# A change to a kernel

A Trainium2 kernel in Tile for eight cores. Each change is traced through the code before it is run; then its result is given, and at the end why.

## The inputs

From the reference program:

~~~python
kernel_name = 'mk_decoder_postln_d1_seqx_r4_678064'
~~~

The reference program's inputs, by name, type and shape, before any split over the cores:

~~~text
x: bfloat16 [16, 100, 512]
ctx_2048: bfloat16 [16, 361, 512]
mask_1xSxS2_ff0: bfloat16 [1, 100, 361]
L0_attn_w_q: bfloat16 [512, 512]
L0_attn_w_k: bfloat16 [512, 512]
L0_attn_w_v: bfloat16 [512, 512]
L0_attn_w_o: bfloat16 [512, 512]
L0_xattn_Wq: bfloat16 [512, 2048]
L0_xattn_bq: bfloat16 [2048]
L0_xattn_Wk: bfloat16 [512, 512]
L0_xattn_bk: bfloat16 [512]
L0_xattn_Wv: bfloat16 [512, 512]
L0_xattn_bv: bfloat16 [512]
L0_xattn_Wo: bfloat16 [2048, 512]
L0_xattn_qn_w: bfloat16 [128]
L0_xattn_kn_w: bfloat16 [128]
L0_ffn_router_w: bfloat16 [512, 8]
L0_ffn_router_b: bfloat16 [8]
L0_ffn_expert_w: bfloat16 [8, 512, 512]
L0_ffn_expert_b: bfloat16 [8, 512]
L0_ffn_proj_w: bfloat16 [512, 512]
L0_ffn_proj_b: bfloat16 [512]
L0_ffn_norm_w: bfloat16 [512]
~~~

## The kernel

This version passes the check below.

~~~python
import concourse.tile as tile
from concourse import mybir
F32 = mybir.dt.float32
BF = mybir.dt.bfloat16
ACT = mybir.ActivationFunctionType
OP = mybir.AluOpType
AX = mybir.AxisListType
S = 100
E = 361
D = 512
NH = 16
NB = 2
T = NB * S
ETILES = [(0, 121), (121, 120), (241, 120)]
def input_shard_spec():
    ax = ("core_a", "core_b", "hbm")
    return {"x": (ax, None, None), "ctx_2048": (ax, None, None)}
def kernel(tc, ins, outs):
    nc = tc.nc
    out = outs[0]
    with nc.allow_low_precision(reason="bf16 matmul operands"), \
            tc.sbuf_pool(name="const", bufs=1) as cp, \
            tc.sbuf_pool(name="wts", bufs=1) as wp, \
            tc.sbuf_pool(name="act", bufs=1) as ap, \
            tc.sbuf_pool(name="work", bufs=2) as wk, \
            tc.psum_pool(name="ps", bufs=2) as ps:
        def pmm(shape=(128, 512), dt=F32):
            return ps.tile(list(shape), dt, tag="mm", name="pmm")
        def psc(shape, dt=F32):
            return ps.tile(list(shape), dt, tag="sc", name="psc")
        def ppt(shape, dt=F32):
            return ps.tile(list(shape), dt, tag="pt", name="ppt")
        def pac(shape, dt=F32):
            return ps.tile(list(shape), dt, tag="ac", name="pac")
        x_sb = ap.tile([S, NB, D], BF, name="x_sb")
        nc.sync.dma_start(out=x_sb[:], in_=ins["x"].rearrange("b s d -> s b d"))
        wT = {}
        for n in ("w_q", "w_k", "w_v"):
            t = wp.tile([128, 4, D], BF, name=n + "T", tag=n[0:3] + "T")
            nc.sync.dma_start_transpose(out=t[:], in_=ins["L0_attn_" + n][:, :])
            wT[n] = t
        ctx_sb = ap.tile([121, NB, 3, D], BF, name="ctx_sb")
        for b in range(NB):
            for j, (e0, en) in enumerate(ETILES):
                nc.sync.dma_start(out=ctx_sb[:en, b, j, :], in_=ins["ctx_2048"][b, e0:e0 + en, :])
        wk_sb = wp.tile([128, 4, D], BF, name="wk_sb", tag="wk_sb")
        nc.sync.dma_start(out=wk_sb[:], in_=ins["L0_xattn_Wk"].rearrange("(c p) n -> p c n", p=128))
        wv_sb = wp.tile([128, 4, D], BF, name="wv_sb", tag="wv_sb")
        nc.sync.dma_start(out=wv_sb[:], in_=ins["L0_xattn_Wv"].rearrange("(c p) n -> p c n", p=128))
        t = wp.tile([128, 4, D], BF, name="w_oT", tag="w_oT")
        nc.sync.dma_start_transpose(out=t[:], in_=ins["L0_attn_w_o"][:, :])
        wT["w_o"] = t
        prm = cp.tile([64, 128], BF, name="prm")
        nc.gpsimd.memset(prm[:], 0.0)
        rows = 0
        prow = {}
        for n, r in (("L0_xattn_bq", 16), ("L0_xattn_bk", 4), ("L0_xattn_bv", 4), ("L0_xattn_qn_w", 1), ("L0_xattn_kn_w", 1)):
            nc.gpsimd.dma_start(out=prm[rows:rows + r, :], in_=ins[n].rearrange("(r p) -> r p", p=128))
            prow[n] = rows
            rows += r
        nc.gpsimd.dma_start(out=prm[rows:rows + 32, :], in_=ins["L0_ffn_expert_b"].rearrange("e (r p) -> (e r) p", p=128))
        prow["expert_b"] = rows
        mask_bf = cp.tile([S, E], BF, name="mask_bf")
        nc.gpsimd.dma_start(out=mask_bf[:], in_=ins["mask_1xSxS2_ff0"][0, :, :])
        rw_bf = cp.tile([128, 4, 8], BF, name="rw_bf")
        nc.gpsimd.dma_start(out=rw_bf[:], in_=ins["L0_ffn_router_w"].rearrange("(c p) e -> p c e", p=128))
        rb_bf = cp.tile([1, 8], BF, name="rb_bf")
        nc.gpsimd.dma_start(out=rb_bf[:], in_=ins["L0_ffn_router_b"][:].unsqueeze(0))
        pb_bf = cp.tile([1, D], BF, name="pb_bf")
        nc.gpsimd.dma_start(out=pb_bf[:], in_=ins["L0_ffn_proj_b"][:].unsqueeze(0))
        nw_bf = cp.tile([S, D], BF, name="nw_bf")
        nc.gpsimd.dma_start(out=nw_bf[:], in_=ins["L0_ffn_norm_w"][:].partition_broadcast(S))
        wq_sb = wp.tile([128, 4, 2048], BF, name="wq_sb", tag="wq_sb")
        for c in range(4):
            nc.sync.dma_start(out=wq_sb[:, c, :], in_=ins["L0_xattn_Wq"][c * 128:(c + 1) * 128, :])
        wo_sb = wp.tile([128, 16, D], BF, name="wo_sb")
        wo_v = ins["L0_xattn_Wo"].rearrange("(c p) n -> p c n", p=128)
        for c in range(4):
            nc.sync.dma_start(out=wo_sb[:, 4 * c:4 * c + 4, :], in_=wo_v[:, 4 * c:4 * c + 4, :])
        ew_sb = []
        for e in range(8):
            t = wp.tile([128, 4, D], BF, name=f"ew{e}", tag=("ew0", "ew1", "w_qT", "w_kT", "w_vT", "wk_sb", "wv_sb", "w_oT")[e])
            nc.sync.dma_start(out=t[:], in_=ins["L0_ffn_expert_w"][e].rearrange("(c p) n -> p c n", p=128))
            ew_sb.append(t)
        pw_sb = wp.tile([128, 4, D], BF, name="pw_sb")
        nc.sync.dma_start(out=pw_sb[:], in_=ins["L0_ffn_proj_w"].rearrange("(c p) n -> p c n", p=128))
        idf = cp.tile([128, 128], F32, name="idf")
        nc.gpsimd.memset(idf[:], 0.0)
        nc.gpsimd.affine_select(out=idf[:], in_=idf[:], compare_op=OP.not_equal, fill=1.0, base=0,
                                pattern=[[-1, 128]], channel_multiplier=1)
        idb = cp.tile([128, 128], BF, name="idb")
        nc.vector.tensor_copy(idb[:], idf[:])
        caus = cp.tile([S, 4, S], BF, name="caus")
        nc.gpsimd.memset(caus[:], 0.0)
        nc.gpsimd.affine_select(out=caus[:], in_=caus[:], compare_op=OP.is_ge, fill=-1e30, base=0,
                                pattern=[[0, 4], [-1, S]], channel_multiplier=1)
        onesd = cp.tile([128, 128], BF, name="onesd")
        nc.vector.memset(onesd[:], 1.0 / 128.0)
        ones = cp.tile([1, 128], BF, name="ones")
        nc.vector.memset(ones[:], 1.0)
        eps6 = cp.tile([128, 1], F32, name="eps6")
        nc.vector.memset(eps6[:], 1e-6)
        eps5 = cp.tile([128, 1], F32, name="eps5")
        nc.vector.memset(eps5[:], 1e-5)
        rw_f = cp.tile([128, 4, 8], F32, name="rw_f")
        nc.vector.tensor_copy(rw_f[:], rw_bf[:])
        pp = ppt([128, 64], BF)
        nc.tensor.transpose(pp[:], prm[:], idb[:64, :64])
        prmT = cp.tile([128, 64], F32, name="prmT")
        nc.vector.tensor_copy(prmT[:], pp[:])
        bq = prmT[:, prow["L0_xattn_bq"]:prow["L0_xattn_bq"] + 16]
        bk = prmT[:, prow["L0_xattn_bk"]:prow["L0_xattn_bk"] + 4]
        bv = prmT[:, prow["L0_xattn_bv"]:prow["L0_xattn_bv"] + 4]
        eb = prmT[:, prow["expert_b"]:prow["expert_b"] + 32]
        gqk = cp.tile([128, 1], F32, name="gqk")
        nc.vector.scalar_tensor_tensor(out=gqk[:], in0=prmT[:, 24:25], scalar=float(128 ** -0.5),
                                       in1=prmT[:, 25:26], op0=OP.mult, op1=OP.mult)
        flip = [0]
        def evac(o, i):
            flip[0] ^= 1
            if flip[0]:
                nc.vector.tensor_copy(o, i)
            else:
                nc.scalar.copy(o, i)
        xT = ap.tile([128, 4, T], BF, name="xT")
        for b in range(NB):
            p = ppt([128, 4, S], BF)
            for c in range(4):
                nc.tensor.transpose(p[:, c, :], x_sb[:, b, c * 128:(c + 1) * 128], idb[:S, :S])
            evac(xT[:, :, b * S:(b + 1) * S], p[:])
        qT = ap.tile([128, 4, T], BF, name="qT")
        kT = ap.tile([128, 4, T], BF, name="kT")
        for dst, w in ((qT, wT["w_q"]), (kT, wT["w_k"])):
            for m2 in range(2):
                p = pmm((128, 2, T))
                for m1 in range(2):
                    m = 2 * m2 + m1
                    for c in range(4):
                        nc.tensor.matmul(p[:, m1, :], w[:, c, m * 128:(m + 1) * 128], xT[:, c, :],
                                         start=(c == 0), stop=(c == 3))
                if dst is qT:
                    nc.scalar.mul(dst[:, 2 * m2:2 * m2 + 2, :], p[:], float(32 ** -0.5))
                else:
                    nc.vector.tensor_copy(dst[:, 2 * m2:2 * m2 + 2, :], p[:])
        va = ap.tile([S, NB, NH, 33], BF, name="va")
        nc.gpsimd.memset(va[:], 1.0)
        for b in range(NB):
            p = pmm((S, NH, 32))
            for c in range(4):
                nc.tensor.matmul(p[:].rearrange("s h d -> s (h d)"), xT[:, c, b * S:(b + 1) * S], wT["w_v"][:, c, :],
                                 start=(c == 0), stop=(c == 3))
            evac(va[:, b, :, 0:32], p[:])
        cT = ap.tile([128, 4, NB, E], BF, name="cT")
        for b in range(NB):
            for j, (e0, en) in enumerate(ETILES):
                p = ppt([128, 4, 122], BF)
                for c in range(4):
                    nc.tensor.transpose(p[:, c, :en], ctx_sb[:en, b, j, c * 128:(c + 1) * 128], idb[:en, :en])
                evac(cT[:, :, b, e0:e0 + en], p[:, :, :en])
        oT = ap.tile([128, 4, T], BF, name="oT")
        x1 = []
        x1T = ap.tile([128, 4, T], BF, name="x1T")
        def layernorm_stats(r, eps):
            st = wk.tile([S, 6], F32, name="st")
            nc.vector.bn_stats(st[:], r)
            mv = wk.tile([S, 2], F32, name="mv")
            nc.vector.bn_aggr(mv[:], st[:])
            l = wk.tile([S, 1], F32, name="lnv")
            nc.scalar.activation(l[:], mv[:, 1:2], ACT.Ln, bias=eps[:S, :])
            rs = wk.tile([S, 1], F32, name="rsd")
            nc.scalar.activation(rs[:], l[:], ACT.Exp, scale=-0.5)
            return mv, rs
        for b in range(NB):
            bs = slice(b * S, (b + 1) * S)
            po = [pac([S, 8, 33]) for _ in range(2)]
            for g in range(4):
                p = psc([S, 4, S])
                nc.tensor.matmul(p[:].rearrange("q h k -> q (h k)"), idb[:S, :S], caus[:].rearrange("q h k -> q (h k)"),
                                 start=True, stop=False, skip_group_check=True)
                rp = slice(32 * g, 32 * g + 32)
                for c in range(4):
                    nc.tensor.matmul(p[:, c, :], qT[rp, c, bs], kT[rp, c, bs], start=False, stop=(c == 3),
                                     skip_group_check=True)
                mx = wk.tile([S, 4], F32, name="mx")
                nc.vector.tensor_reduce(mx[:], p[:], axis=AX.X, op=OP.max)
                t = wk.tile([S, 4, S], BF, name="tsub")
                nc.vector.tensor_tensor(t[:], p[:], mx[:].unsqueeze(2).to_broadcast([S, 4, S]), op=OP.subtract)
                pe = wk.tile([S, 4, S], BF, name="pexp")
                nc.scalar.activation(pe[:], t[:], ACT.Exp)
                pt = ppt([S, 4, S], BF)
                for c in range(4):
                    nc.tensor.transpose(pt[:, c, :], pe[:, c, :], idb[:S, :S])
                pts = wk.tile([S, 4, S], BF, name="pts")
                evac(pts[:], pt[:])
                for c in range(4):
                    h = 4 * c + g
                    nc.tensor.matmul(po[h // 8][:, h % 8, :], pts[:, c, :], va[:, b, h, :], start=True, stop=True,
                                     skip_group_check=True)
            o_sb = wk.tile([S, NH, 32], BF, name="o_sb")
            for hf in range(2):
                rs = wk.tile([S, 8, 1], F32, name="rs8")
                nc.vector.reciprocal(rs[:], po[hf][:, :, 32:33])
                nc.vector.tensor_tensor(o_sb[:, 8 * hf:8 * hf + 8, :], po[hf][:, :, 0:32],
                                        rs[:].to_broadcast([S, 8, 32]), op=OP.mult)
            p = ppt([128, 4, S], BF)
            for c in range(4):
                nc.tensor.transpose(p[:, c, :], o_sb[:].rearrange("s h d -> s (h d)")[:, c * 128:(c + 1) * 128], idb[:S, :S])
            evac(oT[:, :, bs], p[:])
            p = pmm((S, D))
            for c in range(4):
                nc.tensor.matmul(p[:], oT[:, c, bs], wT["w_o"][:, c, :], start=(c == 0), stop=(c == 3))
            r = wk.tile([S, D], F32, name="r")
            nc.vector.tensor_tensor(r[:], p[:], x_sb[:, b, :], op=OP.add)
            mv, rs = layernorm_stats(r[:], eps5)
            xb = wk.tile([S, D], BF, name="xb")
            nc.vector.tensor_scalar(xb[:], r[:], mv[:, 0:1], rs[:], op0=OP.subtract, op1=OP.mult)
            xf = ap.tile([S, D], F32, name=f"x1f{b}")
            nc.gpsimd.tensor_scalar(xf[:], r[:], mv[:, 0:1], rs[:], op0=OP.subtract, op1=OP.mult)
            x1.append(xf)
            p = ppt([128, 4, S], BF)
            for c in range(4):
                nc.tensor.transpose(p[:, c, :], xb[:, c * 128:(c + 1) * 128], idb[:S, :S])
            evac(x1T[:, :, bs], p[:])
        kxT = ap.tile([128, 4, NB, E], BF, name="kxT")
        v_sb = ap.tile([121, NB, 3, D], BF, name="v_sb")
        for b in range(NB):
            for g in range(4):
                p = pmm((128, E))
                for c in range(4):
                    nc.tensor.matmul(p[:], wk_sb[:, c, g * 128:(g + 1) * 128], cT[:, c, b, :], start=(c == 0), stop=(c == 3))
                kr = wk.tile([128, E], BF, name="kr")
                nc.vector.tensor_scalar(kr[:], p[:], bk[:, g:g + 1], None, op0=OP.add)
                sq = wk.tile([128, E], BF, name="ksq")
                nc.scalar.activation(sq[:], p[:], ACT.Square, bias=bk[:, g:g + 1])
                p2 = pmm((128, E))
                nc.tensor.matmul(p2[:], onesd[:], sq[:], start=True, stop=True)
                ln = wk.tile([128, E], F32, name="kln")
                nc.scalar.activation(ln[:], p2[:], ACT.Ln, bias=eps6[:])
                rk = wk.tile([128, E], BF, name="krs")
                nc.scalar.activation(rk[:], ln[:], ACT.Exp, scale=-0.5)
                nc.vector.tensor_tensor(kxT[:, g, b, :], kr[:], rk[:], op=OP.mult)
            for j, (e0, en) in enumerate(ETILES):
                p = pmm((121, D))
                for c in range(4):
                    nc.tensor.matmul(p[:en, :], cT[:, c, b, e0:e0 + en], wv_sb[:, c, :], start=(c == 0), stop=(c == 3))
                evac(v_sb[:en, b, j, :], p[:en, :])
        qxT = ap.tile([128, NH, T], BF, name="qxT")
        for h2 in range(8):
            p = pmm((128, 2, T))
            for hh in range(2):
                h = 2 * h2 + hh
                for c in range(4):
                    nc.tensor.matmul(p[:, hh, :], wq_sb[:, c, h * 128:(h + 1) * 128], x1T[:, c, :], start=(c == 0), stop=(c == 3))
            qr = wk.tile([128, 2, T], BF, name="qr")
            sq = wk.tile([128, 2, T], BF, name="qsq")
            for hh in range(2):
                h = 2 * h2 + hh
                nc.vector.tensor_scalar(qr[:, hh, :], p[:, hh, :], bq[:, h:h + 1], gqk[:], op0=OP.add, op1=OP.mult)
                nc.scalar.activation(sq[:, hh, :], p[:, hh, :], ACT.Square, bias=bq[:, h:h + 1])
            p2 = pmm((128, 2, T))
            nc.tensor.matmul(p2[:].rearrange("p a t -> p (a t)"), onesd[:], sq[:].rearrange("p a t -> p (a t)"), start=True, stop=True)
            ln = wk.tile([128, 2, T], F32, name="qln")
            nc.scalar.activation(ln[:], p2[:], ACT.Ln, bias=eps6[:])
            rq = wk.tile([128, 2, T], BF, name="qrs")
            nc.scalar.activation(rq[:], ln[:], ACT.Exp, scale=-0.5)
            nc.vector.tensor_tensor(qxT[:, 2 * h2:2 * h2 + 2, :], qr[:], rq[:], op=OP.mult)
        oxT = ap.tile([128, NH, T], BF, name="oxT")
        x2 = []
        x2T = ap.tile([128, 4, T], BF, name="x2T")
        wbc = ap.tile([128, 8, T], BF, name="wbc")
        for b in range(NB):
            bs = slice(b * S, (b + 1) * S)
            for g in range(4):
                P4 = []
                sm = wk.tile([S, 4], F32, name="sm")
                for hh in range(4):
                    h = 4 * g + hh
                    p = psc([S, E])
                    nc.tensor.matmul(p[:], qxT[:, h, bs], kxT[:, g, b, :], start=True, stop=True)
                    tt = wk.tile([S, E], F32, name="tt")
                    nm = wk.tile([S, 1], F32, name="nm")
                    nc.vector.tensor_tensor_reduce(tt[:], p[:], mask_bf[:], scale=-1.0, scalar=3e38, op0=OP.add,
                                                   op1=OP.min, accum_out=nm[:])
                    pe = wk.tile([S, E], BF, name="pe", bufs=8)
                    nc.scalar.activation(pe[:], tt[:], ACT.Exp, bias=nm[:], scale=-1.0, accum_out=sm[:, hh:hh + 1])
                    P4.append(pe)
                rs = wk.tile([S, 4], F32, name="rs4")
                nc.vector.reciprocal(rs[:], sm[:])
                dg = wk.tile([S, 4, S], BF, name="dg")
                for hh in range(4):
                    nc.vector.tensor_scalar(dg[:, hh, :], idb[:S, :S], rs[:, hh:hh + 1], None, op0=OP.mult)
                po = pac([128, 4 * S])
                for j, (e0, en) in enumerate(ETILES):
                    pt = ppt([121, 4, S])
                    for hh in range(4):
                        nc.tensor.matmul(pt[:en, hh, :], P4[hh][:, e0:e0 + en], dg[:, hh, :], start=True, stop=True,
                                         skip_group_check=True)
                    pts = wk.tile([121, 4, S], BF, name="ptx")
                    evac(pts[:en], pt[:en])
                    nc.tensor.matmul(po[:], v_sb[:en, b, j, g * 128:(g + 1) * 128], pts[:en].rearrange("e h q -> e (h q)"),
                                     start=(j == 0), stop=(j == 2))
                nc.scalar.activation(oxT[:, 4 * g:4 * g + 4, bs], po[:].rearrange("p (h q) -> p h q", h=4), ACT.Identity,
                                     bias=bv[:, g:g + 1])
            p = pmm((S, D))
            for h in range(NH):
                nc.tensor.matmul(p[:], oxT[:, h, bs], wo_sb[:, h, :], start=(h == 0), stop=(h == NH - 1))
            r = wk.tile([S, D], F32, name="r")
            nc.vector.tensor_tensor(r[:], p[:], x1[b][:], op=OP.add)
            mv, rs = layernorm_stats(r[:], eps5)
            xf = ap.tile([S, D], F32, name=f"x2f{b}")
            nc.vector.tensor_scalar(xf[:], r[:], mv[:, 0:1], rs[:], op0=OP.subtract, op1=OP.mult)
            x2.append(xf)
            p = ppt([128, 4, S], F32)
            for c in range(4):
                nc.tensor.transpose(p[:, c, :], xf[:, c * 128:(c + 1) * 128], idf[:S, :S])
            nc.vector.tensor_copy(x2T[:, :, bs], p[:])
            x2Tf = wk.tile([128, 4, S], F32, name="x2Tf")
            nc.scalar.copy(x2Tf[:], p[:])
            pl = ppt([S, 8])
            for c in range(4):
                nc.tensor.matmul(pl[:], x2Tf[:, c, :], rw_f[:, c, :], start=(c == 0), stop=False)
            nc.tensor.matmul(pl[:], ones[:, :S], rb_bf[:], start=False, stop=True)
            lg = wk.tile([S, 8], F32, name="lg")
            nc.vector.tensor_copy(lg[:], pl[:])
            m8 = wk.tile([S, 8], F32, name="m8")
            nc.vector.max(m8[:], lg[:])
            nm = wk.tile([S, 1], F32, name="nm1")
            nc.vector.tensor_scalar(nm[:], m8[:, 0:1], -1.0, None, op0=OP.mult)
            ex = wk.tile([S, 8], F32, name="ex")
            nc.scalar.activation(ex[:], lg[:], ACT.Exp, bias=nm[:])
            sel = wk.tile([S, 8], F32, name="sel")
            ss = wk.tile([S, 1], F32, name="ss")
            nc.vector.scalar_tensor_tensor(out=sel[:], in0=lg[:], scalar=m8[:, 1:2], in1=ex[:], op0=OP.is_ge, op1=OP.mult,
                                           accum_out=ss[:])
            rr = wk.tile([S, 1], F32, name="rr")
            nc.vector.reciprocal(rr[:], ss[:])
            wb = wk.tile([S, 8], F32, name="wb")
            nc.vector.tensor_scalar(wb[:], sel[:], rr[:], None, op0=OP.mult)
            wx = wk.tile([S, 8, 128], BF, name="wx")
            nc.vector.tensor_copy(wx[:], wb[:].unsqueeze(2).to_broadcast([S, 8, 128]))
            for hf in range(2):
                p = ppt([128, 4, S])
                for e in range(4):
                    nc.tensor.matmul(p[:, e, :], wx[:, 4 * hf + e, :], idb[:S, :S], start=True, stop=True, skip_group_check=True)
                evac(wbc[:, 4 * hf:4 * hf + 4, bs], p[:])
        pcs = [pac([128, 2, T]) for _ in range(2)]
        for e in range(8):
            hs = wk.tile([128, 4, T], BF, name="hs")
            for f2 in range(2):
                p = pmm((128, 2, T))
                for f1 in range(2):
                    f = 2 * f2 + f1
                    for c in range(4):
                        nc.tensor.matmul(p[:, f1, :], ew_sb[e][:, c, f * 128:(f + 1) * 128], x2T[:, c, :], start=(c == 0), stop=(c == 3))
                for f1 in range(2):
                    f = 2 * f2 + f1
                    nc.scalar.activation(hs[:, f, :], p[:, f1, :], ACT.Silu, bias=eb[:, 4 * e + f:4 * e + f + 1])
            gs = wk.tile([128, 4, T], BF, name="gs")
            nc.vector.tensor_tensor(gs[:], hs[:], wbc[:, e, :].unsqueeze(1).to_broadcast([128, 4, T]), op=OP.mult)
            for f2 in range(2):
                nc.tensor.matmul(pcs[f2][:].rearrange("p a t -> p (a t)"), idb[:],
                                 gs[:, 2 * f2:2 * f2 + 2, :].rearrange("p a t -> p (a t)"), start=(e == 0), stop=(e == 7))
        cmT = ap.tile([128, 4, T], BF, name="cmT")
        for f2 in range(2):
            evac(cmT[:, 2 * f2:2 * f2 + 2, :], pcs[f2][:])
        fin = ap.tile([128, NB, D], BF, name="fin")
        nc.gpsimd.memset(fin[:], 0.0)
        every = wp.tile([128, 8, NB * D], BF, name="every", tag="wq_sb")
        for b in range(NB):
            bs = slice(b * S, (b + 1) * S)
            p = pmm((S, D))
            for c in range(4):
                nc.tensor.matmul(p[:], cmT[:, c, bs], pw_sb[:, c, :], start=(c == 0), stop=False)
            nc.tensor.matmul(p[:], ones[:, :S], pb_bf[:], start=False, stop=True)
            y = wk.tile([S, D], F32, name="r")
            nc.vector.tensor_tensor(y[:], p[:], x2[b][:], op=OP.add)
            sq = wk.tile([S, D], F32, name="ysq")
            ss = wk.tile([S, 1], F32, name="yss")
            nc.scalar.activation(sq[:], y[:], ACT.Square, accum_out=ss[:])
            l = wk.tile([S, 1], F32, name="lnv")
            nc.scalar.activation(l[:], ss[:], ACT.Ln, bias=eps6[:S, :], scale=1.0 / D)
            rs = wk.tile([S, 1], F32, name="rsd")
            nc.scalar.activation(rs[:], l[:], ACT.Exp, scale=-0.5)
            z = wk.tile([S, D], F32, name="z")
            nc.vector.scalar_tensor_tensor(out=z[:], in0=y[:], scalar=rs[:], in1=nw_bf[:], op0=OP.mult, op1=OP.mult)
            z2 = wk.tile([S, D], F32, name="z2")
            nc.vector.tensor_tensor(z2[:], z[:], x2[b][:], op=OP.add)
            mv, rs = layernorm_stats(z2[:], eps5)
            nc.vector.tensor_scalar(fin[:S, b, :], z2[:], mv[:, 0:1], rs[:], op0=OP.subtract, op1=OP.mult)
        with tc.collective(replica_groups=[list(range(8))], shared_outs=[every[:]], sems=1) as cc:
            (recv,) = cc.sems
            cc.remote_dma_broadcast_einops(every[:], fin[:].rearrange("p b d -> p (b d)"), remote_sem=recv, repeat="R p f -> S p R f")
            cc.wait_inc(recv, 16, acquire=[every[:]])
        nc.sync.dma_start(out=out.rearrange("(r b) s d -> s r b d", b=NB),
                          in_=every[:S].rearrange("s r (b d) -> s r b d", b=NB))
~~~

## The check

Each version is built for the chip and then run in the instruction-level simulator with its race detector on. The run must end, and the outputs must be finite and agree with the reference within bounds. A version can fail by a data race, a semaphore race, a deadlock, NaN or inf, wrong values, a read of memory that it has not written, or a refusal by the build. The simulator fills memory that was never written with NaN and refuses most reads of bytes that still belong to an earlier tile. Tile gives a tile its slot at its first write; tiles of one tag take their slots in the order in which the code first writes them, while other ready work may be reordered; a deadlock over slots is found when the kernel is built.

## Change 1, to the kernel above

~~~diff
--- before.py
+++ after.py
@@ -1,5 +1,7 @@
+from contextlib import ExitStack
 import concourse.tile as tile
 from concourse import mybir
+from concourse.libnrt import PhysicalAddress, get_dma_mask_from_physical, logical_to_physical_core_id
 F32 = mybir.dt.float32
 BF = mybir.dt.bfloat16
 ACT = mybir.ActivationFunctionType
@@ -15,6 +17,15 @@
 def input_shard_spec():
     ax = ("core_a", "core_b", "hbm")
     return {"x": (ax, None, None), "ctx_2048": (ax, None, None)}
+def _routes(arm):
+    rank = arm.logical % 8
+    base = arm.logical - rank
+    node = arm.node_id_4
+    def pa(r):
+        return PhysicalAddress.from_phys(logical_to_physical_core_id(base + r, node), node_id=node)
+    dst = pa(0)
+    masks = [get_dma_mask_from_physical(pa(r).phys, dst.phys) for r in range(8)]
+    return rank, dst.pnc, dst.rid, masks[rank], sum(bin(m).count("1") for m in masks[1:])
 def kernel(tc, ins, outs):
     nc = tc.nc
     out = outs[0]
@@ -23,7 +34,8 @@
             tc.sbuf_pool(name="wts", bufs=1) as wp, \
             tc.sbuf_pool(name="act", bufs=1) as ap, \
             tc.sbuf_pool(name="work", bufs=2) as wk, \
-            tc.psum_pool(name="ps", bufs=2) as ps:
+            tc.psum_pool(name="ps", bufs=2) as ps, \
+            ExitStack() as es:
         def pmm(shape=(128, 512), dt=F32):
             return ps.tile(list(shape), dt, tag="mm", name="pmm")
         def psc(shape, dt=F32):
@@ -32,6 +44,7 @@
             return ps.tile(list(shape), dt, tag="pt", name="ppt")
         def pac(shape, dt=F32):
             return ps.tile(list(shape), dt, tag="ac", name="pac")
+        nc.scalar.preload_act_table_set("natural_log_exp_and_others")
         x_sb = ap.tile([S, NB, D], BF, name="x_sb")
         nc.sync.dma_start(out=x_sb[:], in_=ins["x"].rearrange("b s d -> s b d"))
         wT = {}
@@ -363,9 +376,10 @@
         cmT = ap.tile([128, 4, T], BF, name="cmT")
         for f2 in range(2):
             evac(cmT[:, 2 * f2:2 * f2 + 2, :], pcs[f2][:])
-        fin = ap.tile([128, NB, D], BF, name="fin")
-        nc.gpsimd.memset(fin[:], 0.0)
-        every = wp.tile([128, 8, NB * D], BF, name="every", tag="wq_sb")
+        fin = ap.tile([S, NB, D], BF, name="fin")
+        every = wp.tile([S, 7, NB, D], BF, name="every", tag="wq_sb")
+        cc = es.enter_context(tc.collective(replica_groups=[list(range(8))], shared_outs=[every[:]], sems=NB))
+        outv = out.rearrange("(r b) s d -> b s r d", b=NB)
         for b in range(NB):
             bs = slice(b * S, (b + 1) * S)
             p = pmm((S, D))
@@ -387,9 +401,14 @@
             nc.vector.tensor_tensor(z2[:], z[:], x2[b][:], op=OP.add)
             mv, rs = layernorm_stats(z2[:], eps5)
             nc.vector.tensor_scalar(fin[:S, b, :], z2[:], mv[:, 0:1], rs[:], op0=OP.subtract, op1=OP.mult)
-        with tc.collective(replica_groups=[list(range(8))], shared_outs=[every[:]], sems=1) as cc:
-            (recv,) = cc.sems
-            cc.remote_dma_broadcast_einops(every[:], fin[:].rearrange("p b d -> p (b d)"), remote_sem=recv, repeat="R p f -> S p R f")
-            cc.wait_inc(recv, 16, acquire=[every[:]])
-        nc.sync.dma_start(out=out.rearrange("(r b) s d -> s r b d", b=NB),
-                          in_=every[:S].rearrange("s r (b d) -> s r b d", b=NB))
+            for arm in tc.SwitchCoreId([mybir.EngineType.Pool], n=128):
+                rank, pid, rid, mask, total = _routes(arm)
+                if rank == 0:
+                    if b == 0:
+                        cc.wait_entry_barrier(synchronizes=[])
+                    cc.wait_inc(cc.sems[b], total, acquire=[every[:, :, b, :]])
+                else:
+                    cc.remote_dma(every[:, rank - 1, b, :], fin[:, b, :], remote_sem=cc.sems[b], local_sem=None,
+                                  pid=pid, routing_id=rid, dma_engine_mask=mask)
+            nc.sync.dma_start(out=outv[b, :, 0, :], in_=fin[:, b, :])
+            nc.sync.dma_start(out=outv[b, :, 1:8, :], in_=every[:, :, b, :])
~~~

### Trace

1. Hunks in order.
- Imports: `ExitStack` and the routing helpers.
- `_routes(arm)`: rank, destination core 0 of the group, this rank's engine mask, and a total of mask bits over senders 1 to 7.
- `es` joins the `with` line.
- `preload_act_table_set` on ScalarE, before everything.
- `fin` shrinks to [100, 2, 512] and loses its memset. `every` becomes [100, 7, 2, 512] on tag `wq_sb`. The collective opens before the last loop with `sems=NB`.
- In the loop, each `b` gets a 128-arm switch on Pool. Rank 0 waits; the others send. Two output DMAs follow, outside the switch.
- The single broadcast, its `wait_inc(recv, 16, ...)` and the final output DMA go.

2. Does the preload leave a wrong table in place? The later functions include Exp, Ln, Square, Identity and Silu. The Trainium skill says the back end puts a table load before every activation that needs one, and that `natural_log_exp_and_others` holds exp and ln. Silu may need another set, which costs time only. This closes.

3. Do the shapes fit? `every` takes 7·2·512·2 = 14,336 bytes per partition, while `wq_sb` takes 4·2048·2 = 16,384, so the slot is large enough. `outv` is `b s r d`; `outv[0, :, 1:8, :]` is [100, 7, 512] and `every[:, :, 0, :]` is the same. `outv[b, :, 0, :]` and `fin[:, b, :]` are both [100, 512]. Rank 1 sends to index 0, rank 4 to index 3, rank 7 to index 6; all lie within 7.

4. Is removing the memset of `fin` a hole? The old tile had 128 partitions and only 100 were computed, so the memset covered 100 to 127. The new tile has 100, and `nc.vector.tensor_scalar(fin[:S, b, :], ...)` writes all of them for each `b` before the send and the store. No unwritten byte of `fin` is read.

5. Semaphore arithmetic. The old wait was 16 for one broadcast from each of eight ranks, which is two increments per rank. The new total is the sum of set mask bits over r = 1 to 7; with two bits per mask it would be 14. Rank 0 no longer sends to itself, so the sum over r = 1 to 7 agrees. The bits are not printed, yet sender and receiver take them from the same function, with the same destination. Semaphore `cc.sems[0]` serves b = 0 and `cc.sems[1]` serves b = 1, so completions of the second half cannot fill the first wait. This meets the Trainium skill's warning that two transfers in flight on one semaphore can satisfy a wait early.

6. Can a sender write core 0's slot while core 0 still reads `wq_sb` there? The last reader of `wq_sb` is the `qxT` loop, well before the collective. `shared_outs=[every[:]]` names the destination to the collective, and rank 0 calls `cc.wait_entry_barrier(synchronizes=[])` once, at b = 0. Senders print no explicit barrier call; whether `remote_dma` waits for the ready signal itself lies in library lines that are not shown. No order violation can be asserted from this.

7. Could the switch deadlock? Rank 0 waits for seven sends of b = 0, and each sender's arm depends on its own `fin[:, 0, :]`. No sender's data depends on rank 0's wait. At b = 1 the same holds. `fin` is never rewritten. `es` is last in the `with`, so the collective closes before the pools do. No cycle appears.

8. Who writes `every` before each read? Trip b = 0 on rank 0: seven remote DMAs write indices 0 to 6 of half 0, `wait_inc(..., acquire=[every[:, :, b, :]])` holds, then `nc.sync.dma_start(out=outv[b, :, 1:8, :], in_=every[:, :, b, :])` reads. That is covered, and b = 1 repeats it for half 1.

9. The same trip on rank 3. The arm runs the `else` branch: it sends `fin[:, 0, :]` to `every[:, 2, 0, :]` on core 0, since `dst = pa(0)`. Nothing is sent to rank 3, because every sender names core 0. Nothing local writes `every` either: no memset remains, and the old broadcast that filled all eight copies is removed. The output DMA stands after the `for arm` loop at the indentation of the `b` loop, so rank 3 executes it as well.

10. What do those bytes hold on rank 3? The slot of tag `wq_sb` was filled by the four `nc.sync.dma_start(out=wq_sb[:, c, :], ...)` loads. The read covers 100 partitions of 7·512 elements for each `b`, all of it data of the earlier tile `wq_sb`. Does the acquire cover it? That call is inside `if rank == 0`, so on rank 3 no such instruction runs. The build may take the arms together as writers, which can satisfy slot ordering, but it puts no data there. Whether the collective's entry transfers ownership of shared outputs on every core is not shown.

11. A second consequence on the same ranks: `nc.sync.dma_start(out=outv[b, :, 0, :], in_=fin[:, b, :])` places rank 3's own result in rank 0's rows. So only core 0 produces a complete output, which may be the intent if only core 0's copy counts. Such a convention would excuse the values, but not the read in step 10.

12. Weighing. Core 0's path is consistent in shape, count and wait. On the other seven cores, every schedule reads `every` with no write to it, in a slot still holding `wq_sb`. That read precedes any comparison of values, so the forecast is a refused read of stale tile data; wrong values on ranks 1 to 7 would come after it. The chief doubt is whether the check models those seven cores' reads strictly.

Verdict before the run: it reads memory that it has not written, or goes out of bounds (chance of passing: 37 in 100).

### Result

The version read memory that it had not written, or went out of bounds.

~~~text
concourse.bass_interp.WorkerFailure: Worker process crashed during simulation: 6 (exit code 1), 7 (exit code 1)
Worker 6 raised RuntimeError: Attempt to read data for sbuf tensor every_1785 (id: 364) accessed memory that's potentially conflicting with
- wq_sb_149 (line 86, id: 20)
(The other workers' errors are in this exception's `raised`, and on stderr.)
~~~

## Why change 1 failed

Another version passed the same check. Against the failing version:

~~~diff
--- before.py
+++ after.py
@@ -401,14 +401,14 @@
             nc.vector.tensor_tensor(z2[:], z[:], x2[b][:], op=OP.add)
             mv, rs = layernorm_stats(z2[:], eps5)
             nc.vector.tensor_scalar(fin[:S, b, :], z2[:], mv[:, 0:1], rs[:], op0=OP.subtract, op1=OP.mult)
-            for arm in tc.SwitchCoreId([mybir.EngineType.Pool], n=128):
+            for arm in tc.SwitchCoreId([mybir.EngineType.Pool, mybir.EngineType.SP], n=128):
                 rank, pid, rid, mask, total = _routes(arm)
                 if rank == 0:
                     if b == 0:
                         cc.wait_entry_barrier(synchronizes=[])
+                    nc.sync.dma_start(out=outv[b, :, 0, :], in_=fin[:, b, :])
                     cc.wait_inc(cc.sems[b], total, acquire=[every[:, :, b, :]])
+                    nc.sync.dma_start(out=outv[b, :, 1:8, :], in_=every[:, :, b, :])
                 else:
                     cc.remote_dma(every[:, rank - 1, b, :], fin[:, b, :], remote_sem=cc.sems[b], local_sem=None,
                                   pid=pid, routing_id=rid, dma_engine_mask=mask)
-            nc.sync.dma_start(out=outv[b, :, 0, :], in_=fin[:, b, :])
-            nc.sync.dma_start(out=outv[b, :, 1:8, :], in_=every[:, :, b, :])
~~~

After the switch, `nc.sync.dma_start(out=outv[b, :, 1:8, :], in_=every[:, :, b, :])` runs on all eight cores. Only rank 0 is sent anything: each `else` arm sends to `dst = pa(0)`, and rank 0 alone announces the count with `acquire=[every[:, :, b, :]]`. On the other ranks no instruction writes `every`. Its slot, tag `wq_sb`, still holds the weights that `nc.sync.dma_start(out=wq_sb[:, c, :], ...)` loaded, so the read meets bytes of an earlier tile. The message names exactly this pair, `every_1785` and `wq_sb_149`, on worker 6; worker 7 also crashed, its error not printed, likely the same read. The old broadcast filled `every` on every core, which protected the old unconditional read there.

The repair adds `mybir.EngineType.SP` to the switch and moves both output DMAs into the `rank == 0` arm, the read of `every` after `wait_inc`. Other ranks no longer read it, so the fault is cured, not silenced. The rule comes from the message and the stated check.

On a chip, by the code, those ranks would store stale weight bytes into their copy of the output: wrong data there, no hang from this read. The passing version leaves those ranks' output unwritten, so only rank 0's copy appears to count, and rank 0's path was sound; whether a run would be harmed is thus not settled by a page (not run).

The trace in hindsight. The forecast was right, for the right cause. Steps 9 and 10 decided it: every sender names core 0, and the read after the switch runs everywhere over the `wq_sb` slot. Step 8 is loose: "`wait_inc(..., acquire=[every[:, :, b, :]])` holds" is false, since by default the call executes nothing; the later read of `every` waits for the count. Step 7's "rank 0's wait" has the same flaw. The numbers recount: 14,336 and 16,384 bytes; 14 assumes two bits per mask, unprinted. Step 6 left the senders' ready handshake to unseen lines; step 10 left ownership on entry open. The result settles that entry does not make the bytes readable, and that such a read is checked on a core other than 0; only workers 6 and 7 are reported, and only worker 6's error is printed. Step 10's "no such instruction runs" misleads: a read after the join waits for the largest count over the arms, and the join pads the other arms up to it, so rank 3's read passes its wait although no data was sent there. Step 11's misplaced rows are gone in the passing version.

To carry over. When an all-core broadcast becomes a gather to one core and nothing local writes the receive buffer, check that each read of it stands inside the receiving core's arm, because on the other cores nothing writes it.
